# A change to a kernel

A Trainium2 kernel in raw Bass. Each change is traced through the code before it is run; then its result is given, and at the end why.

## The inputs

From the reference program:

~~~python
kernel_name = 'mk_adj_resnorm_d1_adj_r2_06c082'
_drawn_inputs = setup_inputs
def setup_inputs(seed: int=0):
    np.random.seed(seed)
    _w = jnp.asarray
    def _rec_inputs():
        import jax
        import jax.numpy as jnp
        _gk = jax.random.key(seed)
        x = -0.0002928 + 1 * jax.random.normal(jax.random.fold_in(_gk, 1), (8, 2048, 128), jnp.float32)
        _a = jax.random.bernoulli(jax.random.fold_in(_gk, 2), 0.0078125, (8, 2048, 2048))
        _a = jnp.logical_or(_a, jnp.eye(2048, dtype=bool))
        _af = _a.astype(jnp.float32)
        _af = _af * jax.random.uniform(jax.random.fold_in(_gk, 3), (8, 2048, 2048), jnp.float32, 0.05, 1)
        adj = _af
        return (x, adj)
    x, adj = _rec_inputs()
    def _L0_gnn_setup():
        import jax, jax.numpy as jnp
        import numpy as np
        ALPHA = 0.2
        MLP_ALPHA = 0.01
        EPS = 1e-05
        def leaky(x, a):
            return jnp.where(x >= 0, x, a * x)
        key = jax.random.key(seed)
        ks = jax.random.split(key, 12)
        B, N, FIN, FOUT, K = (4, 2048, 128, 128, 64)
        s = 0.05
        return {'h': jax.random.normal(ks[0], (B, N, FIN), jnp.float32), 'adj': jax.random.uniform(ks[1], (B, N, N), jnp.float32), 'W': jax.random.normal(ks[2], (FIN, FOUT), jnp.float32) * s, 'a': jax.random.normal(ks[3], (FOUT, 1), jnp.float32) * s, 'ln_g': jnp.ones((FOUT,), jnp.float32), 'ln_b': jnp.zeros((FOUT,), jnp.float32), 'W1': jax.random.normal(ks[4], (FOUT, FOUT), jnp.float32) * s, 'b1': jnp.zeros((FOUT,), jnp.float32), 'W2': jax.random.normal(ks[5], (FOUT, FOUT), jnp.float32) * s, 'b2': jnp.zeros((FOUT,), jnp.float32), 'W3': jax.random.normal(ks[6], (FOUT, FOUT), jnp.float32) * s, 'b3': jnp.zeros((FOUT,), jnp.float32), 'k': K}
    _L0_gnn_all = _L0_gnn_setup()
    _L0_gnn_in = {k: v for k, v in _L0_gnn_all.items() if k in ('W', 'a', 'ln_g', 'ln_b', 'W1', 'b1', 'W2', 'b2', 'W3', 'b3')}
    del _L0_gnn_all
    return {'x': x, 'adj': adj, 'L0_gnn_W': _L0_gnn_in['W'], 'L0_gnn_a': _L0_gnn_in['a'], 'L0_gnn_ln_g': _L0_gnn_in['ln_g'], 'L0_gnn_ln_b': _L0_gnn_in['ln_b'], 'L0_gnn_W1': _L0_gnn_in['W1'], 'L0_gnn_b1': _L0_gnn_in['b1'], 'L0_gnn_W2': _L0_gnn_in['W2'], 'L0_gnn_b2': _L0_gnn_in['b2'], 'L0_gnn_W3': _L0_gnn_in['W3'], 'L0_gnn_b3': _L0_gnn_in['b3']}
def setup_inputs(seed=0):
    import zlib
    import numpy as np
    out = dict(_drawn_inputs(seed))
    spreads = {'L0_gnn_ln_g': (1.0, 0.2),
     'L0_gnn_ln_b': (0.0, 0.1),
     'L0_gnn_b1': (0.0, 0.1),
     'L0_gnn_b2': (0.0, 0.1),
     'L0_gnn_b3': (0.0, 0.1)}
    factors = {'adj': 6.205, 'L0_gnn_a': 5.857}
    for name, (base, spread) in spreads.items():
        noise = np.random.default_rng([zlib.crc32(name.encode()), seed]).standard_normal(out[name].shape)
        drawn = base * np.exp(spread * noise) if base else spread * noise
        out[name] = jnp.asarray(drawn.astype(out[name].dtype))
    for name, factor in factors.items():
        out[name] = (out[name] * factor).astype(out[name].dtype)
    return out
~~~

## The kernel

This version passes the check below.

~~~python
import concourse.bass as bass
from concourse import mybir
from contextlib import ExitStack
B, N, F, BLK = 8, 2048, 128, 64
P = 128
TG = 4
ROWS = TG * P
GROUPS = B * N // ROWS
GPB = N // ROWS
BG = ROWS // BLK
EPS = 1e-5
SLOPE_E, SLOPE = 0.2, 0.01
FIRST, LAST = -3, GROUPS + 3
LOOP_FROM, LOOP_TO = 5, 29
class Group:
    def __init__(self, i, k):
        self.i, self.k = i, k
    def __add__(self, d):
        return Group(self.i, self.k + d)
    def __sub__(self, d):
        return Group(self.i, self.k - d)
    def real(self):
        return not isinstance(self.i, int) or 0 <= 4 * self.i + self.k < GROUPS
    def ring(self, size):
        return self.k % size
    def batch(self):
        return self.i + self.k // GPB
    def done(self, per=1):
        return self.i * (4 * per) + (self.k + 1) * per
    def dma_done(self, dmas=1):
        return (self.i + self.k // 4 + 1) * (16 * dmas)
def wait(eng, sem, group, per=1):
    if isinstance(group.i, int) and group.done(per) <= 0:
        return
    eng.wait_ge(sem, group.done(per))
def slots(eng, slot, late=0):
    for n in range(FIRST, LOOP_FROM - late):
        slot(Group(0, n))
    with eng.Fori(LOOP_FROM // 4, LOOP_TO // 4) as i:
        for k in range(4):
            slot(Group(i, LOOP_FROM % 4 + k - late))
    for n in range(LOOP_TO - late, LAST + 1):
        slot(Group(0, n))
def program(nc, x, adj, W, a, ln_g, ln_b, W1, b1, W2, b2, W3, b3, out):
    f32, bf16 = mybir.dt.float32, mybir.dt.bfloat16
    ALU, ACT, AX = mybir.AluOpType, mybir.ActivationFunctionType, mybir.AxisListType
    ctx = ExitStack()
    with ctx:
        def sb(name, shape, dt=f32):
            return ctx.enter_context(nc.sbuf_tensor(name, shape, dt))
        def ps(name, shape, dt=f32):
            return ctx.enter_context(nc.psum_tensor(name, shape, dt))
        def sem(name):
            return ctx.enter_context(nc.semaphore(name))
        W_sb, W1_sb, W2_sb, W3_sb = (sb(f"{n}_sb", [P, F]) for n in ("W", "W1", "W2", "W3"))
        a_sb, b1_sb, b2_sb = (sb(f"{n}_sb", [P, 1]) for n in ("a", "b1", "b2"))
        g_bc, b_bc, b3_bc = (sb(f"{n}_bc", [P, F]) for n in ("g", "b", "b3"))
        WT = sb("WT", [P, F])
        WW1 = sb("WW1", [P, F])
        wa_bc = sb("wa_bc", [P, F])
        a_wide = sb("a_wide", [P, P])
        Wc, W3c, b3c = sb("Wc", [P, F]), sb("W3c", [P, F]), sb("b3c", [P, F])
        wmean = sb("wmean", [P, 3])
        ident = sb("ident", [P, P])
        ones_f = sb("ones_f", [P, P])
        ones = sb("ones", [P, P], bf16)
        b3_hi, b3_mid, b3_lo = (sb(f"b3_{n}", [P, F], bf16) for n in ("hi", "mid", "lo"))
        b3_rest, b3_rest2 = sb("b3_rest", [P, F]), sb("b3_rest2", [P, F])
        b3_rows = sb("b3_rows", [P, TG, F], bf16)
        b3_sel = sb("b3_sel", [P, F])
        b3_sel2 = sb("b3_sel2", [P, F])
        eps = sb("eps", [P, 1])
        xt = [sb(f"x{i}", [P, TG, F]) for i in range(4)]
        at = [sb(f"adj{i}", [P, TG, BLK]) for i in range(4)]
        xw = [sb(f"xw{i}", [P, TG, F]) for i in range(2)]
        e_x = [sb(f"e_x{i}", [P, TG]) for i in range(2)]
        e_lk = [sb(f"e_lk{i}", [P, TG]) for i in range(2)]
        score = [sb(f"score{i}", [P, TG, BLK]) for i in range(2)]
        smax = [sb(f"smax{i}", [P, TG]) for i in range(2)]
        prob = [sb(f"prob{i}", [P, TG, BLK]) for i in range(2)]
        psum_ = [sb(f"probsum{i}", [P, TG]) for i in range(2)]
        pinv = [sb(f"probinv{i}", [P, TG]) for i in range(2)]
        pT = [sb(f"pT{i}", [P, TG, 2, BLK]) for i in range(2)]
        sx = [sb(f"sx{i}", [P, ROWS]) for i in range(2)]
        y1 = [sb(f"y1_{i}", [P, ROWS]) for i in range(2)]
        y2 = [sb(f"y2_{i}", [P, ROWS]) for i in range(2)]
        up1 = [sb(f"up1_{i}", [P, ROWS]) for i in range(2)]
        up2 = [sb(f"up2_{i}", [P, ROWS]) for i in range(2)]
        b1_up, b2_up = sb("b1_up", [P, 1]), sb("b2_up", [P, 1])
        b1_s, b2_s, b2_all, b2_wide = sb("b1_s", [P, 1]), sb("b2_s", [P, 1]), sb("b2_all", [P, 1]), sb("b2_wide", [P, P])
        junk = sb("junk", [P, 2, TG, F])
        ssq = [sb(f"ssq{i}", [P, TG]) for i in range(2)]
        u = [sb(f"u{i}", [P, TG, F]) for i in range(4)]
        t1 = [sb(f"t{i}", [P, TG, F]) for i in range(2)]
        r = [sb(f"r{i}", [P, TG, F]) for i in range(2)]
        stats = sb("stats", [P, 2, TG, 6])
        mv = [sb(f"mv{i}", [P, TG, 2]) for i in range(2)]
        o = [sb(f"o{i}", [P, TG, F]) for i in range(4)]
        small = lambda n: [[sb(f"{n}{j}{i}", [P, TG]) for i in range(2)] for j in range(2)]
        var, lnv, y0, y0sq, corr, rstd = (small(n) for n in ("var", "lnv", "y0_", "y0sq", "corr", "rstd"))
        nmr = [sb(f"nmr{i}", [P, TG]) for i in range(2)]
        pt_ps = [ps(f"pt_ps{i}", [P, 512]) for i in range(2)]
        sx_ps, y1_ps, y2_ps = ps("sx_ps", [P, 512]), ps("y1_ps", [P, 512]), ps("y2_ps", [P, 512])
        z_ps = [ps(f"z_ps{i}", [P, TG, F]) for i in range(2)]
        w_loaded = sem("w_loaded")
        const_made = sem("const_made")
        setup_pe = sem("setup_pe")
        setup_dve = sem("setup_dve")
        x_loaded = [sem(f"x_loaded{i}") for i in range(4)]
        adj_loaded = [sem(f"adj_loaded{i}") for i in range(4)]
        stored = [sem(f"stored{i}") for i in range(4)]
        xw_made = sem("xw_made")
        e_summed = sem("e_summed")
        e_made = sem("e_made")
        scaled = sem("scaled")
        max_made = sem("max_made")
        shifted = sem("shifted")
        exp_made = sem("exp_made")
        sum_made = sem("sum_made")
        inv_made = sem("inv_made")
        prob_made = sem("prob_made")
        transposed = sem("transposed")
        pT_made = sem("pT_made")
        sx_done = sem("sx_done")
        sx_made = sem("sx_made")
        l1_done = sem("l1_done")
        up1_made = sem("up1_made")
        up2_made = sem("up2_made")
        y1_made = sem("y1_made")
        l2_done = sem("l2_done")
        y2_made = sem("y2_made")
        z_done = sem("z_done")
        ssq_made = sem("ssq_made")
        u_made = sem("u_made")
        t_made = sem("t_made")
        r_made = sem("r_made")
        stats_made = sem("stats_made")
        mv_made = sem("mv_made")
        var_made, ln_made, y0_made, sq_made, corr_made, rstd_made = (
            [sem(f"{n}{j}") for j in range(2)]
            for n in ("var_made", "ln_made", "y0_made", "sq_made", "corr_made", "rstd_made"))
        nmr_made = sem("nmr_made")
        o_made = sem("o_made")
        x_flat = x.rearrange("b n f -> (b n) f")
        out_flat = out.rearrange("b n f -> (b n) f")
        def rows_of(flat, g):
            return bass.AP(tensor=flat.tensor, offset=g.i * (4 * ROWS * F) + g.k * (ROWS * F),
                           ap=[[F, P], [P * F, TG], [1, F]])
        def blocks_of(g, t):
            step = BLK * (N + 1)
            return bass.AP(tensor=adj.tensor, offset=g.batch() * (N * N) + ((g.k % GPB) * BG + t) * step,
                           ap=[[N, BLK], [2 * step, TG], [1, BLK]])
        def wide(v):
            return v[:, :].rearrange("p (s o) -> p s o", o=1).broadcast_to([P, TG, BLK])
        def each_tile(v):
            return v[:, :].rearrange("p (o f) -> p o f", o=1).broadcast_to([P, TG, F])
        block = ctx.enter_context(nc.Block())
        @block.sync
        def _(sync):
            def load(g):
                if not g.real():
                    return
                wait(sync, sx_done, g - 4)
                wait(sync, u_made, g - 4)
                sync.dma_start(xt[g.ring(4)][:, :, :], rows_of(x_flat, g)).then_inc(x_loaded[g.ring(4)], 16)
                wait(sync, scaled, g - 4)
                for t in range(2):
                    sync.dma_start(at[g.ring(4)][BLK * t:BLK * t + BLK, :, :],
                                   blocks_of(g, t)).then_inc(adj_loaded[g.ring(4)], 16)
            def slot(n):
                load(n + 4)
                g = n - 4
                if g.real():
                    wait(sync, o_made, g)
                    sync.dma_start(rows_of(out_flat, g), o[g.ring(4)][:, :, :]).then_inc(stored[g.ring(4)], 16)
            load(Group(0, 0))
            weights = [(W_sb, W), (a_sb, a), (W1_sb, W1), (W3_sb, W3), (W2_sb, W2)]
            for dst, src in weights:
                sync.dma_start(dst[:, :], src[:, :]).then_inc(w_loaded, 16)
            for dst, src in ((b1_sb, b1), (b2_sb, b2)):
                sync.dma_start(dst[:, :], src.rearrange("(p o) -> p o", o=1)).then_inc(w_loaded, 16)
            for dst, src in ((g_bc, ln_g), (b_bc, ln_b), (b3_bc, b3)):
                sync.dma_start(dst[:, :], src.rearrange("(o f) -> o f", o=1).broadcast_to([P, F])).then_inc(w_loaded, 16)
            slots(sync, slot, late=1)
            for k in range(4):
                sync.wait_ge(stored[k], 16 * (GROUPS // 4))
        @block.gpsimd
        def _(pool):
            pool.memset(ident[:, :], 0.0).then_inc(const_made, 1)
            pool.memset(ones_f[:, :], 1.0).then_inc(const_made, 1)
            pool.wait_ge(const_made, 1)
            pool.affine_select(out=ident[:, :], in_=ident[:, :], compare_op=ALU.not_equal, fill=1.0,
                               base=0, pattern=[[-1, P]], channel_multiplier=1).then_inc(const_made, 1)
            pool.memset(ones[:, :], 1.0).then_inc(const_made, 1)
            pool.memset(eps[:, :], EPS).then_inc(const_made, 1)
            pool.memset(b3_rows[:, :, :], 0.0).then_inc(const_made, 1)
            for i in range(2):
                pool.memset(pT[i][:, :, :, :], 0.0).then_inc(const_made, 1)
            pool.wait_ge(setup_dve, 3)
            def slot(n):
                g = n - 4
                if g.real():
                    wait(pool, r_made, g)
                    if not isinstance(g.i, int) or g.k >= 4:
                        pool.wait_ge(stored[g.ring(4)], (g - 4).dma_done())
                g = n + 1
                if g.real():
                    wait(pool, inv_made, g)
                    wait(pool, exp_made, g)
                    pool.tensor_tensor(prob[g.ring(2)][:, :, :], prob[g.ring(2)][:, :, :],
                                       wide(pinv[g.ring(2)]), ALU.mult).then_inc(prob_made, 1)
                g = n + 2
                if g.real():
                    pool.wait_ge(adj_loaded[g.ring(4)], g.dma_done(2))
                    wait(pool, e_made, g)
                    wait(pool, exp_made, g - 2)
                    pool.tensor_tensor(score[g.ring(2)][:, :, :], at[g.ring(4)][:, :, :],
                                       wide(e_lk[g.ring(2)]), ALU.mult).then_inc(scaled, 1)
                g = n + 3
                if g.real():
                    pool.wait_ge(x_loaded[g.ring(4)], g.dma_done())
                    wait(pool, e_summed, g - 2)
                    pool.tensor_tensor(xw[g.ring(2)][:, :, :], xt[g.ring(4)][:, :, :], each_tile(wa_bc),
                                       ALU.mult).then_inc(xw_made, 1)
                g = n + 2
                if g.real():
                    wait(pool, max_made, g)
                    wait(pool, scaled, g)
                    pool.tensor_tensor(score[g.ring(2)][:, :, :], score[g.ring(2)][:, :, :],
                                       wide(smax[g.ring(2)]), ALU.subtract).then_inc(shifted, 1)
                g = n - 4
                if g.real():
                    pool.wait_ge(const_made, 8)
                    wait(pool, rstd_made[1], g)
                    wait(pool, nmr_made, g)
                    for s in range(TG):
                        last = pool.tensor_scalar(o[g.ring(4)][:, s, :], r[g.ring(2)][:, s, :],
                                                  rstd[1][g.ring(2)][:, s:s + 1], nmr[g.ring(2)][:, s:s + 1],
                                                  op0=ALU.mult, op1=ALU.add)
                    last.then_inc(o_made, 1)
            slots(pool, slot)
        @block.vector
        def _(dve):
            dve.wait_ge(w_loaded, 16 * 10)
            dve.wait_ge(const_made, 8)
            V = nc.vector
            V.tensor_scalar(a_wide[:, :], ones_f[:, :], a_sb[:, 0:1], None, op0=ALU.mult).then_inc(setup_dve, 1)
            dve.wait_ge(setup_pe, 1)
            V.tensor_copy(WT[:, :], sx_ps[:, 0:P]).then_inc(setup_dve, 1)
            dve.wait_ge(setup_pe, 2)
            V.tensor_copy(wa_bc[:, :], y1_ps[:, 0:F]).then_inc(setup_dve, 1)
            dve.wait_ge(setup_pe, 3)
            V.tensor_copy(WW1[:, :], y2_ps[:, 0:F]).then_inc(setup_dve, 1)
            done = 4
            for j, (src, dst) in enumerate(((W_sb, Wc), (W3_sb, W3c), (b3_bc, b3c))):
                V.tensor_reduce(wmean[:, j:j + 1], src[:, :], op=ALU.add, axis=AX.X).then_inc(setup_dve, 1)
                dve.wait_ge(setup_dve, done + 1)
                V.tensor_scalar(wmean[:, j:j + 1], wmean[:, j:j + 1], 1.0 / F, None, op0=ALU.mult).then_inc(setup_dve, 1)
                dve.wait_ge(setup_dve, done + 2)
                V.tensor_scalar(dst[:, :], src[:, :], wmean[:, j:j + 1], None, op0=ALU.subtract).then_inc(setup_dve, 1)
                done += 3
            def then(instruction):
                nonlocal done
                instruction.then_inc(setup_dve, 1)
                done += 1
                dve.wait_ge(setup_dve, done)
            then(V.tensor_scalar(b1_up[:, :], b1_sb[:, :], 1 - SLOPE, None, op0=ALU.mult))
            then(V.tensor_scalar(b1_s[:, :], b1_sb[:, :], SLOPE, None, op0=ALU.mult))
            dve.wait_ge(setup_pe, 4)
            then(V.tensor_tensor(b2_all[:, :], b2_sb[:, :], y1_ps[:, F:F + 1], ALU.add))
            then(V.tensor_scalar(b2_up[:, :], b2_all[:, :], 1 - SLOPE, None, op0=ALU.mult))
            then(V.tensor_scalar(b2_s[:, :], b2_all[:, :], SLOPE, None, op0=ALU.mult))
            then(V.tensor_scalar(b2_wide[:, :], ones_f[:, :], b2_s[:, 0:1], None, op0=ALU.mult))
            dve.wait_ge(setup_pe, 5)
            then(V.tensor_tensor(b3c[:, :], b3c[:, :], y2_ps[:, F:2 * F], ALU.add))
            then(V.tensor_copy(b3_hi[:, :], b3c[:, :]))
            then(V.tensor_tensor(b3_rest[:, :], b3c[:, :], b3_hi[:, :], ALU.subtract))
            then(V.tensor_copy(b3_mid[:, :], b3_rest[:, :]))
            then(V.tensor_tensor(b3_rest2[:, :], b3_rest[:, :], b3_mid[:, :], ALU.subtract))
            then(V.tensor_copy(b3_lo[:, :], b3_rest2[:, :]))
            then(V.tensor_scalar(b3_sel[:, :], b3_hi[:, :], ident[:, 0:1], None, op0=ALU.mult))
            then(V.scalar_tensor_tensor(b3_sel2[:, :], b3_mid[:, :], ident[:, 1:2], b3_sel[:, :], op0=ALU.mult, op1=ALU.add))
            then(V.scalar_tensor_tensor(b3_sel[:, :], b3_lo[:, :], ident[:, 2:3], b3_sel2[:, :], op0=ALU.mult, op1=ALU.add))
            V.tensor_copy(b3_rows[:, :, :], each_tile(b3_sel)).then_inc(setup_dve, 1)
            def newton(j, g, step):
                q = g.ring(2)
                if step == 0:
                    wait(dve, y0_made[j], g)
                    V.tensor_tensor(y0sq[j][q][:, :], y0[j][q][:, :], y0[j][q][:, :], ALU.mult).then_inc(sq_made[j], 1)
                elif step == 1:
                    wait(dve, sq_made[j], g)
                    V.scalar_tensor_tensor(corr[j][q][:, :], y0sq[j][q][:, :], -0.5, var[j][q][:, :],
                                           op0=ALU.mult, op1=ALU.mult).then_inc(corr_made[j], 1)
                else:
                    wait(dve, corr_made[j], g)
                    V.scalar_tensor_tensor(rstd[j][q][:, :], corr[j][q][:, :], 1.5, y0[j][q][:, :],
                                           op0=ALU.add, op1=ALU.mult).then_inc(rstd_made[j], 1)
            def leaky(dst, src_ps, up):
                return V.scalar_tensor_tensor(dst[:, :], src_ps[:, :], SLOPE, up[:, :], op0=ALU.mult, op1=ALU.add)
            def slot(n):
                up, cur, prev, n1, n2 = n + 1, n, n - 1, n - 3, n - 4
                front, ahead = n + 2, n + 3
                if up.real():
                    q = up.ring(2)
                    wait(dve, exp_made, up)
                    V.tensor_reduce(psum_[q][:, :], prob[q][:, :, :], op=ALU.add, axis=AX.X).then_inc(sum_made, 1)
                if n1.real():
                    q = n1.ring(2)
                    wait(dve, ssq_made, n1, TG)
                    V.tensor_scalar(var[0][q][:, :], ssq[q][:, :], 1.0 / F, EPS, op0=ALU.mult,
                                    op1=ALU.add).then_inc(var_made[0], 1)
                    newton(0, n1, 0)
                if up.real():
                    q = up.ring(2)
                    wait(dve, sum_made, up)
                    V.reciprocal(pinv[q][:, :], psum_[q][:, :]).then_inc(inv_made, 1)
                if n1.real():
                    wait(dve, var_made[0], n1)
                    newton(0, n1, 1)
                if n2.real():
                    newton(1, n2, 0)
                if n1.real():
                    newton(0, n1, 2)
                if n2.real():
                    newton(1, n2, 1)
                if cur.real():
                    dve.wait_ge(x_loaded[cur.ring(4)], cur.dma_done())
                    wait(dve, r_made, cur - 4)
                    V.tensor_tensor(u[cur.ring(4)][:, :, :], xt[cur.ring(4)][:, :, :], each_tile(b_bc),
                                    ALU.add).then_inc(u_made, 1)
                if n2.real():
                    newton(1, n2, 2)
                if n1.real():
                    q = n1.ring(2)
                    wait(dve, rstd_made[0], n1)
                    wait(dve, r_made, n1 - 2)
                    for s in range(TG):
                        last = V.scalar_tensor_tensor(t1[q][:, s, :], z_ps[q][:, s, :], rstd[0][q][:, s:s + 1],
                                                      g_bc[:, :], op0=ALU.mult, op1=ALU.mult)
                    last.then_inc(t_made, 1)
                if prev.real():
                    q = prev.ring(2)
                    wait(dve, up2_made, prev)
                    wait(dve, z_done, prev - 2)
                    leaky(y2[q], y2_ps, up2[q]).then_inc(y2_made, 1)
                if n2.real():
                    q = n2.ring(2)
                    wait(dve, rstd_made[1], n2)
                    V.scalar_tensor_tensor(nmr[q][:, :], mv[q][:, :, 0], -1.0, rstd[1][q][:, :],
                                           op0=ALU.mult, op1=ALU.mult).then_inc(nmr_made, 1)
                if n1.real():
                    q = n1.ring(2)
                    wait(dve, t_made, n1)
                    wait(dve, u_made, n1)
                    wait(dve, o_made, n1 - 2)
                    V.tensor_tensor(r[q][:, :, :], t1[q][:, :, :], u[n1.ring(4)][:, :, :], ALU.add).then_inc(r_made, 1)
                if n1.real():
                    q = n1.ring(2)
                    wait(dve, r_made, n1)
                    wait(dve, mv_made, n1 - 2)
                    for s in range(TG):
                        last = V.bn_stats(stats[:, q, s, :], r[q][:, s, :])
                    last.then_inc(stats_made, 1)
                if front.real():
                    q = front.ring(2)
                    wait(dve, scaled, front)
                    wait(dve, shifted, front - 2)
                    V.tensor_reduce(smax[q][:, :], score[q][:, :, :], op=ALU.max, axis=AX.X).then_inc(max_made, 1)
                if cur.real():
                    q = cur.ring(2)
                    wait(dve, up1_made, cur)
                    wait(dve, l2_done, cur - 2)
                    leaky(y1[q], y1_ps, up1[q]).then_inc(y1_made, 1)
                if ahead.real():
                    q = ahead.ring(2)
                    wait(dve, e_summed, ahead)
                    wait(dve, scaled, ahead - 2)
                    V.scalar_tensor_tensor(e_lk[q][:, :], e_x[q][:, :], SLOPE_E, e_x[q][:, :],
                                           op0=ALU.mult, op1=ALU.max).then_inc(e_made, 1)
                if n1.real():
                    q = n1.ring(2)
                    dve.wait_ge(const_made, 8)
                    wait(dve, stats_made, n1)
                    wait(dve, nmr_made, n1 - 2)
                    for s in range(TG):
                        last = V.bn_aggr(mv[q][:, s, :], stats[:, q, s, :])
                    last.then_inc(mv_made, 1)
                    wait(dve, mv_made, n1)
                    V.tensor_scalar(var[1][q][:, :], mv[q][:, :, 1], EPS, None, op0=ALU.add).then_inc(var_made[1], 1)
            slots(dve, slot)
        @block.scalar
        def _(act):
            S = nc.scalar
            act.preload_act_table_set("natural_log_exp_and_others")
            act.wait_ge(w_loaded, 16 * 10)
            act.wait_ge(const_made, 8)
            act.wait_ge(setup_dve, 19)
            def root(j, g):
                q = g.ring(2)
                wait(act, var_made[j], g)
                S.activation(lnv[j][q][:, :], var[j][q][:, :], ACT.Ln).then_inc(ln_made[j], 1)
            def root_exp(j, g):
                q = g.ring(2)
                wait(act, ln_made[j], g)
                if j == 0:
                    wait(act, rstd_made[j], g - 2)
                S.activation(y0[j][q][:, :], lnv[j][q][:, :], ACT.Exp, scale=-0.5).then_inc(y0_made[j], 1)
            def squares(g, tiles):
                q = g.ring(2)
                wait(act, z_done, g)
                wait(act, var_made[0], g - 2)
                for s in tiles:
                    wait(act, ssq_made, g - 2, TG)
                    S.activation(junk[:, q, s, :], z_ps[q][:, s, :], ACT.Square,
                                 accum_out=ssq[q][:, s:s + 1]).then_inc(ssq_made, 1)
            def slot(n):
                front, up, prev, back, n2 = n + 2, n + 1, n - 1, n - 2, n - 4
                if n2.real():
                    root(1, n2)
                if back.real():
                    squares(back, (0, 1))
                if n2.real():
                    root_exp(1, n2)
                if n.real():
                    q = n.ring(2)
                    wait(act, sx_done, n)
                    wait(act, z_done, n - 2)
                    S.activation(sx[q][:, :], sx_ps[:, :], ACT.Copy).then_inc(sx_made, 1)
                if back.real():
                    squares(back, (2,))
                if prev.real():
                    q = prev.ring(2)
                    wait(act, l2_done, prev)
                    wait(act, y2_made, prev - 2)
                    S.activation(up2[q][:, :], y2_ps[:, :], ACT.Relu, bias=b2_up[:, 0:1],
                                 scale=1 - SLOPE).then_inc(up2_made, 1)
                if up.real():
                    q = up.ring(2)
                    wait(act, transposed, up)
                    wait(act, sx_done, up - 2)
                    for half in range(2):
                        for t in range(2):
                            last = S.activation(
                                pT[q][BLK * t:BLK * t + BLK, half:TG:2, t, :],
                                pt_ps[q][BLK * half:BLK * half + BLK, 0:2 * P].rearrange(
                                    "p (h t i) -> p h t i", h=2, t=2)[:, :, t, :], ACT.Copy)
                    last.then_inc(pT_made, 1)
                ahead = n + 3
                if ahead.real():
                    q = ahead.ring(2)
                    wait(act, xw_made, ahead)
                    wait(act, e_made, ahead - 2)
                    for s in range(TG):
                        last = S.activation(xw[q][:, s, :], xw[q][:, s, :], ACT.Identity, accum_out=e_x[q][:, s:s + 1])
                    last.then_inc(e_summed, 1)
                if n.real():
                    q = n.ring(2)
                    wait(act, l1_done, n)
                    wait(act, y1_made, n - 2)
                    S.activation(up1[q][:, :], y1_ps[:, :], ACT.Relu, bias=b1_up[:, 0:1],
                                 scale=1 - SLOPE).then_inc(up1_made, 1)
                if back.real():
                    squares(back, (3,))
                    q = back.ring(2)
                    wait(act, ssq_made, back, TG)
                    S.activation(lnv[0][q][:, :], ssq[q][:, :], ACT.Ln, scale=1.0 / F, bias=eps[:, 0:1]).then_inc(ln_made[0], 1)
                if front.real():
                    q = front.ring(2)
                    wait(act, shifted, front)
                    wait(act, transposed, front - 2)
                    S.activation(prob[q][:, :, :], score[q][:, :, :], ACT.Exp).then_inc(exp_made, 1)
                if back.real():
                    root_exp(0, back)
            slots(act, slot)
        @block.tensor
        def _(pe):
            T = nc.tensor
            pe.wait_ge(w_loaded, 16 * 10)
            pe.wait_ge(const_made, 3)
            T.transpose(sx_ps[:, 0:P], W_sb[:, :], ident[:, :]).then_inc(setup_pe, 1)
            pe.wait_ge(setup_dve, 2)
            T.matmul(y1_ps[:, 0:F], a_wide[:, :], WT[:, :], start=True, stop=True).then_inc(setup_pe, 1)
            T.matmul(y2_ps[:, 0:F], WT[:, :], W1_sb[:, :], start=True, stop=True).then_inc(setup_pe, 1)
            pe.wait_ge(setup_dve, 15)
            T.matmul(y1_ps[:, F:F + 1], W2_sb[:, :], b1_s[:, :], start=True, stop=True).then_inc(setup_pe, 1)
            pe.wait_ge(setup_dve, 19)
            T.matmul(y2_ps[:, F:2 * F], b2_wide[:, :], W3c[:, :], start=True, stop=True).then_inc(setup_pe, 1)
            def layer(out_ps, weights, rhs):
                return T.matmul(out_ps[:, :], weights[:, :], rhs[:, :], start=True, stop=True)
            def slot(n):
                up, prev = n + 1, n - 1
                if n.real():
                    q = n.ring(2)
                    wait(pe, pT_made, n)
                    pe.wait_ge(x_loaded[n.ring(4)], n.dma_done())
                    wait(pe, sx_made, n - 1)
                    if isinstance(n.i, int) and n.k == 0:
                        pe.wait_ge(setup_dve, 29)
                    for s in range(TG):
                        last = T.matmul(sx_ps[:, s * P:(s + 1) * P], xt[n.ring(4)][:, s, :],
                                        pT[q][:, s, :, :].rearrange("p t i -> p (t i)"), start=True, stop=True)
                    last.then_inc(sx_done, 1)
                if prev.real():
                    wait(pe, y1_made, prev)
                    wait(pe, y2_made, prev - 1)
                    layer(y2_ps, W2_sb, y1[prev.ring(2)]).then_inc(l2_done, 1)
                if up.real():
                    q = up.ring(2)
                    wait(pe, prob_made, up)
                    wait(pe, pT_made, up - 2)
                    for h in range(2):
                        last = T.transpose(pt_ps[q][:, h * P:(h + 1) * P],
                                           prob[q][:, 2 * h:2 * h + 2, :].rearrange("p t j -> p (t j)"), ident[:, :])
                    last.then_inc(transposed, 1)
                if n.real():
                    wait(pe, sx_made, n)
                    wait(pe, y1_made, n - 1)
                    layer(y1_ps, WW1, sx[n.ring(2)]).then_inc(l1_done, 1)
                if prev.real():
                    q = prev.ring(2)
                    wait(pe, t_made, prev - 2)
                    T.matmul(z_ps[q][:, :, :].rearrange("p s f -> p (s f)"), ones[:, :],
                             b3_rows[:, :, :].rearrange("p s f -> p (s f)"), start=True, stop=False)
                    for s in range(TG):
                        T.matmul(z_ps[q][:, s, :], sx[q][:, s * P:(s + 1) * P], Wc[:, :], start=False, stop=False)
                    wait(pe, y2_made, prev)
                    for s in range(TG):
                        last = T.matmul(z_ps[q][:, s, :], y2[q][:, s * P:(s + 1) * P], W3c[:, :], start=False,
                                        stop=s == TG - 1)
                    last.then_inc(z_done, 1)
            slots(pe, slot)
_NAMES = ["x", "adj"] + ["L0_gnn_" + n for n in ("W", "a", "ln_g", "ln_b", "W1", "b1", "W2", "b2", "W3", "b3")]
def kernel(**inputs):
    import numpy as np
    import concourse.bacc as bacc
    from concourse.bass_utils import run_bass_kernel_spmd
    nc = bacc.Bacc("TRN2", target_bir_lowering=False, num_devices=1)
    arrays, args = {}, []
    for name in _NAMES:
        array = np.ascontiguousarray(inputs[name])
        arrays[f"in_{name}"] = array
        args.append(nc.dram_tensor(f"in_{name}", array.shape, mybir.dt.from_np(array.dtype), kind="ExternalInput").ap())
    args.append(nc.dram_tensor("out", (B, N, F), mybir.dt.float32, kind="ExternalOutput").ap())
    program(nc, *args)
    done = run_bass_kernel_spmd(nc, [arrays], core_ids=[0])
    return done.results[0]["out"]
~~~

## The check

Each version is built for the chip and then run in the instruction-level simulator with its race detector on. The run must end, and the outputs must be finite and agree with the reference within bounds. A version can fail by a data race, a semaphore race, a deadlock, NaN or inf, wrong values, a read of memory that it has not written, or a refusal by the build. The simulator fills memory that was never written with NaN and refuses most reads of bytes that still belong to an earlier tile.

## Change 1, to the kernel above

~~~diff
--- before.py
+++ after.py
@@ -57,6 +57,7 @@
         g_bc, b_bc, b3_bc = (sb(f"{n}_bc", [P, F]) for n in ("g", "b", "b3"))
         WT = sb("WT", [P, F])
         WW1 = sb("WW1", [P, F])
+        W2T, W23 = sb("W2T", [P, F]), sb("W23", [P, F])
         wa_bc = sb("wa_bc", [P, F])
         a_wide = sb("a_wide", [P, P])
         Wc, W3c, b3c = sb("Wc", [P, F]), sb("W3c", [P, F]), sb("b3c", [P, F])
@@ -85,7 +86,6 @@
         y1 = [sb(f"y1_{i}", [P, ROWS]) for i in range(2)]
         y2 = [sb(f"y2_{i}", [P, ROWS]) for i in range(2)]
         up1 = [sb(f"up1_{i}", [P, ROWS]) for i in range(2)]
-        up2 = [sb(f"up2_{i}", [P, ROWS]) for i in range(2)]
         b1_up, b2_up = sb("b1_up", [P, 1]), sb("b2_up", [P, 1])
         b1_s, b2_s, b2_all, b2_wide = sb("b1_s", [P, 1]), sb("b2_s", [P, 1]), sb("b2_all", [P, 1]), sb("b2_wide", [P, P])
         junk = sb("junk", [P, 2, TG, F])
@@ -106,6 +106,7 @@
         const_made = sem("const_made")
         setup_pe = sem("setup_pe")
         setup_dve = sem("setup_dve")
+        setup_w2 = sem("setup_w2")
         x_loaded = [sem(f"x_loaded{i}") for i in range(4)]
         adj_loaded = [sem(f"adj_loaded{i}") for i in range(4)]
         stored = [sem(f"stored{i}") for i in range(4)]
@@ -125,7 +126,6 @@
         sx_made = sem("sx_made")
         l1_done = sem("l1_done")
         up1_made = sem("up1_made")
-        up2_made = sem("up2_made")
         y1_made = sem("y1_made")
         l2_done = sem("l2_done")
         y2_made = sem("y2_made")
@@ -247,6 +247,7 @@
             V.tensor_scalar(a_wide[:, :], ones_f[:, :], a_sb[:, 0:1], None, op0=ALU.mult).then_inc(setup_dve, 1)
             dve.wait_ge(setup_pe, 1)
             V.tensor_copy(WT[:, :], sx_ps[:, 0:P]).then_inc(setup_dve, 1)
+            V.tensor_copy(W2T[:, :], sx_ps[:, P:2 * P]).then_inc(setup_w2, 1)
             dve.wait_ge(setup_pe, 2)
             V.tensor_copy(wa_bc[:, :], y1_ps[:, 0:F]).then_inc(setup_dve, 1)
             dve.wait_ge(setup_pe, 3)
@@ -282,6 +283,8 @@
             then(V.scalar_tensor_tensor(b3_sel2[:, :], b3_mid[:, :], ident[:, 1:2], b3_sel[:, :], op0=ALU.mult, op1=ALU.add))
             then(V.scalar_tensor_tensor(b3_sel[:, :], b3_lo[:, :], ident[:, 2:3], b3_sel2[:, :], op0=ALU.mult, op1=ALU.add))
             V.tensor_copy(b3_rows[:, :, :], each_tile(b3_sel)).then_inc(setup_dve, 1)
+            dve.wait_ge(setup_pe, 6)
+            V.tensor_scalar(W23[:, :], y2_ps[:, 2 * F:3 * F], SLOPE, None, op0=ALU.mult).then_inc(setup_dve, 1)
             def newton(j, g, step):
                 q = g.ring(2)
                 if step == 0:
@@ -295,8 +298,6 @@
                     wait(dve, corr_made[j], g)
                     V.scalar_tensor_tensor(rstd[j][q][:, :], corr[j][q][:, :], 1.5, y0[j][q][:, :],
                                            op0=ALU.add, op1=ALU.mult).then_inc(rstd_made[j], 1)
-            def leaky(dst, src_ps, up):
-                return V.scalar_tensor_tensor(dst[:, :], src_ps[:, :], SLOPE, up[:, :], op0=ALU.mult, op1=ALU.add)
             def slot(n):
                 up, cur, prev, n1, n2 = n + 1, n, n - 1, n - 3, n - 4
                 front, ahead = n + 2, n + 3
@@ -338,11 +339,6 @@
                         last = V.scalar_tensor_tensor(t1[q][:, s, :], z_ps[q][:, s, :], rstd[0][q][:, s:s + 1],
                                                       g_bc[:, :], op0=ALU.mult, op1=ALU.mult)
                     last.then_inc(t_made, 1)
-                if prev.real():
-                    q = prev.ring(2)
-                    wait(dve, up2_made, prev)
-                    wait(dve, z_done, prev - 2)
-                    leaky(y2[q], y2_ps, up2[q]).then_inc(y2_made, 1)
                 if n2.real():
                     q = n2.ring(2)
                     wait(dve, rstd_made[1], n2)
@@ -369,8 +365,9 @@
                 if cur.real():
                     q = cur.ring(2)
                     wait(dve, up1_made, cur)
-                    wait(dve, l2_done, cur - 2)
-                    leaky(y1[q], y1_ps, up1[q]).then_inc(y1_made, 1)
+                    wait(dve, z_done, cur - 2)
+                    V.scalar_tensor_tensor(y1[q][:, :], y1_ps[:, :], SLOPE, up1[q][:, :],
+                                           op0=ALU.mult, op1=ALU.add).then_inc(y1_made, 1)
                 if ahead.real():
                     q = ahead.ring(2)
                     wait(dve, e_summed, ahead)
@@ -431,9 +428,9 @@
                 if prev.real():
                     q = prev.ring(2)
                     wait(act, l2_done, prev)
-                    wait(act, y2_made, prev - 2)
-                    S.activation(up2[q][:, :], y2_ps[:, :], ACT.Relu, bias=b2_up[:, 0:1],
-                                 scale=1 - SLOPE).then_inc(up2_made, 1)
+                    wait(act, z_done, prev - 2)
+                    S.activation(y2[q][:, :], y2_ps[:, :], ACT.Relu, bias=b2_up[:, 0:1],
+                                 scale=1 - SLOPE).then_inc(y2_made, 1)
                 if up.real():
                     q = up.ring(2)
                     wait(act, transposed, up)
@@ -477,7 +474,8 @@
             T = nc.tensor
             pe.wait_ge(w_loaded, 16 * 10)
             pe.wait_ge(const_made, 3)
-            T.transpose(sx_ps[:, 0:P], W_sb[:, :], ident[:, :]).then_inc(setup_pe, 1)
+            T.transpose(sx_ps[:, 0:P], W_sb[:, :], ident[:, :])
+            T.transpose(sx_ps[:, P:2 * P], W2_sb[:, :], ident[:, :]).then_inc(setup_pe, 1)
             pe.wait_ge(setup_dve, 2)
             T.matmul(y1_ps[:, 0:F], a_wide[:, :], WT[:, :], start=True, stop=True).then_inc(setup_pe, 1)
             T.matmul(y2_ps[:, 0:F], WT[:, :], W1_sb[:, :], start=True, stop=True).then_inc(setup_pe, 1)
@@ -485,6 +483,8 @@
             T.matmul(y1_ps[:, F:F + 1], W2_sb[:, :], b1_s[:, :], start=True, stop=True).then_inc(setup_pe, 1)
             pe.wait_ge(setup_dve, 19)
             T.matmul(y2_ps[:, F:2 * F], b2_wide[:, :], W3c[:, :], start=True, stop=True).then_inc(setup_pe, 1)
+            pe.wait_ge(setup_w2, 1)
+            T.matmul(y2_ps[:, 2 * F:3 * F], W2T[:, :], W3c[:, :], start=True, stop=True).then_inc(setup_pe, 1)
             def layer(out_ps, weights, rhs):
                 return T.matmul(out_ps[:, :], weights[:, :], rhs[:, :], start=True, stop=True)
             def slot(n):
@@ -495,7 +495,7 @@
                     pe.wait_ge(x_loaded[n.ring(4)], n.dma_done())
                     wait(pe, sx_made, n - 1)
                     if isinstance(n.i, int) and n.k == 0:
-                        pe.wait_ge(setup_dve, 29)
+                        pe.wait_ge(setup_dve, 30)
                     for s in range(TG):
                         last = T.matmul(sx_ps[:, s * P:(s + 1) * P], xt[n.ring(4)][:, s, :],
                                         pT[q][:, s, :, :].rearrange("p t i -> p (t i)"), start=True, stop=True)
@@ -504,6 +504,10 @@
                     wait(pe, y1_made, prev)
                     wait(pe, y2_made, prev - 1)
                     layer(y2_ps, W2_sb, y1[prev.ring(2)]).then_inc(l2_done, 1)
+                if n.real():
+                    wait(pe, sx_made, n)
+                    wait(pe, y1_made, n - 1)
+                    layer(y1_ps, WW1, sx[n.ring(2)]).then_inc(l1_done, 1)
                 if up.real():
                     q = up.ring(2)
                     wait(pe, prob_made, up)
@@ -512,10 +516,6 @@
                         last = T.transpose(pt_ps[q][:, h * P:(h + 1) * P],
                                            prob[q][:, 2 * h:2 * h + 2, :].rearrange("p t j -> p (t j)"), ident[:, :])
                     last.then_inc(transposed, 1)
-                if n.real():
-                    wait(pe, sx_made, n)
-                    wait(pe, y1_made, n - 1)
-                    layer(y1_ps, WW1, sx[n.ring(2)]).then_inc(l1_done, 1)
                 if prev.real():
                     q = prev.ring(2)
                     wait(pe, t_made, prev - 2)
@@ -523,6 +523,8 @@
                              b3_rows[:, :, :].rearrange("p s f -> p (s f)"), start=True, stop=False)
                     for s in range(TG):
                         T.matmul(z_ps[q][:, s, :], sx[q][:, s * P:(s + 1) * P], Wc[:, :], start=False, stop=False)
+                    for s in range(TG):
+                        T.matmul(z_ps[q][:, s, :], y1[q][:, s * P:(s + 1) * P], W23[:, :], start=False, stop=False)
                     wait(pe, y2_made, prev)
                     for s in range(TG):
                         last = T.matmul(z_ps[q][:, s, :], y2[q][:, s * P:(s + 1) * P], W3c[:, :], start=False,
~~~

### Trace

1. The diff, in order.
 - Buffers: `W2T` and `W23` added (512 B per partition each); both `up2` buffers removed (4 KiB per partition).
 - Semaphores: `setup_w2` added; `up2_made` removed.
 - DVE setup: a copy `sx_ps[:, P:2 * P]` to `W2T`; after `b3_rows`, a read of `y2_ps[:, 2 * F:3 * F]` into `W23`.
 - DVE loop: helper `leaky` and the `y2` block go; the `y1` block waits on `z_done` of cur-2 in place of `l2_done`.
 - ACT: Relu writes `y2`, waits `z_done` of prev-2, increments `y2_made`.
 - PE setup: a second transpose into bank `sx_ps`; a sixth matmul into bank `y2_ps`; the wait 29 becomes 30.
 - PE loop: the `l1` matmul moves ahead of the transposes; four `W23` matmuls join each `z_ps` group.

2. Algebra. Formerly `y2 = SLOPE*y2_ps + up2`, and z took `y2.T @ W3c`. The linear part is `SLOPE * y1.T @ (W2 @ W3c)`. The transpose gives `W2T = W2.T`, and `matmul(.., W2T, W3c)` computes lhsT.T @ rhs = `W2 @ W3c`, indexed [k, f]. DVE scales it by `SLOPE`. The loop matmul has lhsT `y1[k, row]` and rhs `W23[k, f]`. The constant part stays in `b3c` through `b2_wide`. The values agree with the reference formula.

3. Counts. `setup_dve`: 4 after `WW1`, 13 after the three means, 15 at `b1_s`, 19 at `b2_wide`, 20 at the `b3c` addition, 28 at the last `then`, 29 at `b3_rows`, 30 at `W23`. The W2T copy increments `setup_w2`, so the literals 2, 3, 15 and 19 keep their meaning. `setup_pe`: the first transpose has no increment and the second gives 1; then 2, 3, 4, 5, and 6 for the new product. Matmuls complete in program order by the Trainium skill's page on TensorE, so 1 covers both transposes.

4. Is `W2T` written before PE reads it? `pe.wait_ge(setup_w2, 1)` follows the copy's own completion. `W3c` is written at count 10, and PE has waited for 19. `W2_sb` is covered by the 160 on `w_loaded`. `W23` is read first in slot 1, after `pe.wait_ge(setup_dve, 30)` in slot 0. All closed.

5. Is the W2T read of `sx_ps` safe from later PE writes there? The next PE write to that bank is group 0's `sx_ps` matmul, behind 30 and behind `setup_w2`. Closed.

6. Does the sixth matmul share bank `y2_ps` with a DVE access? `y2_ps` is [P, 512] fp32, 2048 bytes, exactly one bank. PE issues:
 `T.matmul(y2_ps[:, F:2 * F], b2_wide...).then_inc(setup_pe, 1)` (count 5),
 `pe.wait_ge(setup_w2, 1)`,
 `T.matmul(y2_ps[:, 2 * F:3 * F], W2T...)`.
 DVE runs `dve.wait_ge(setup_pe, 5)` and then `V.tensor_tensor(b3c.., y2_ps[:, F:2 * F], ALU.add)`. `setup_w2` was raised just after `WT`, before count 3, so that wait is met long before. Nothing makes the sixth matmul wait for count 20, the completion of the `b3c` addition. Count 5 frees DVE to read columns 128..255 exactly while PE goes on to write columns 256..383 of the same bank on all four quadrants.

7. Do disjoint columns excuse it? The Trainium skill's PSUM page says collisions go by bank × 32-partition quadrant, with disjoint columns colliding too, and that hardware does not arbitrate. Both operands span 128 partitions, so every quadrant is shared. The earlier writes to this bank were fenced: the fifth matmul has `pe.wait_ge(setup_dve, 19)`, after `WW1` was copied at 4; the `y1_ps` column write waits 15, after `wa_bc` at 3. The new matmul alone lacks such a wait. The pair is unordered, and the schedule puts the two back to back.

8. Does `start=True` on the sixth matmul spoil columns 128..255? It clears bits in the bank, not data. A checker blind to banks would therefore see right values there.

9. Loop, `y1` ring. `y1[q]` is read by the l2 matmul and by the `W23` matmuls, both before `last.then_inc(z_done, 1)`. DVE writes group n after `wait(dve, z_done, cur - 2)`. For n = 2 that is count 1, from group 0's z. Closed.

10. Loop, `y2` and `y2_ps`. ACT writes `y2[q]` after `z_done` of prev-2, whose matmuls were its readers. PE rewrites `y2_ps` after `wait(pe, y2_made, prev - 1)`, now raised by ACT, the sole reader of that bank. DVE's `W23` read comes before any DVE slot, and l2 of group 0 needs `y1_made` 1, later on the DVE queue. Closed.

11. Deadlock by the new order? Slot 10: PE runs sx 10, l2 9, l1 10 (needs `sx_made` 10), transposes 11, z 9 (needs `t_made` of group 7 and `y2_made` of group 9). ACT copies sx 10 after `z_done` 8 (PE slot 9), writes y2 9 after l2, then pT 11, then `up1` 10 after l1. DVE reaches t1 of group 7 (`n1`), whose squares were ACT slot 9, then `y1` 10 needing `z_done` 8. No cycle. In slots -3 to 0, missing groups are skipped by `real()`; at slot 32, prev = 31 still gets l2, y2 and z, with `z_done` 29 already raised. Loop slots use `Group(i, 1+k)`, and negative offsets give valid counts.

12. Operands. ACT Relu reads fp32 PSUM and writes fp32 SBUF; the transposes are fp32 128×128 into 512 aligned bytes; `W23` comes from one PSUM input. In the z group the new matmuls are `start=False, stop=False` inside an open group. Legal. SBUF shrinks by 3 KiB.

13. Weighing. Values, counts and the loop ordering hold. One access remains open: the `W23` setup matmul writing bank `y2_ps` against DVE's `b3c` read, with only `setup_w2` between, which does not order them. It is met once, in setup, before any group. The forecast is a PSUM bank conflict; the doubt is only whether the detector counts disjoint columns of one bank.

Verdict before the run: it fails with a data race (chance of passing: 30 in 100).

### Result

The version failed with a data race.

~~~text
PsumBankConflict: PSUM bank conflict (core 0): DVE READ(y2_ps) and the earlier PE WRITE(y2_ps) both use PSUM bank 4, partitions 0-31, and nothing orders them: the earlier instruction is PE instruction #7 and engine DVE is only synchronized with PE instructions through #6.
Prior Instruction I-1941 :  PE Matmult wait:S[setup_w2]>=1 out=[dt.float32@y2_ps_set+256:[[512, 128], [1, 128]]] in=[dt.float32@W3c_set:[[128, 128], [1, 128]], dt.float32@W2T_set:[[128, 128], [1, 128]]] start_tensor_calc=True stop_tensor_calc=True tile_size=(128, 128) tile_position=(0, 0)  update:S[setup_pe]++1
Current Instruction I-598 : DVE TensorTensor wait:S[setup_pe]>=5 out=[dt.float32@b3c_set:[[128, 128], [1, 128]]] in=[dt.float32@b3c_set:[[128, 128], [1, 128]], dt.float32@y2_ps_set+128:[[512, 128], [1, 128]]] op=AluOpType.add  update:S[setup_dve]++1
~~~

## Trying a fix

Step 6 found this fault. PE #7 is the sixth matmul, writing `y2_ps_set+256`; I-598 is the `b3c` addition reading `y2_ps_set+128`. Its `setup_pe` wait for 5 reaches only #6. PE must wait for `setup_dve` 20 before #7.

~~~diff
--- before.py
+++ after.py
@@ -485,4 +485,5 @@
             T.matmul(y2_ps[:, F:2 * F], b2_wide[:, :], W3c[:, :], start=True, stop=True).then_inc(setup_pe, 1)
             pe.wait_ge(setup_w2, 1)
+            pe.wait_ge(setup_dve, 20)
             T.matmul(y2_ps[:, 2 * F:3 * F], W2T[:, :], W3c[:, :], start=True, stop=True).then_inc(setup_pe, 1)
             def layer(out_ps, weights, rhs):
~~~

`b2_wide` is count 19 and the `b3c` addition is 20, so the added wait puts the sixth matmul after that read. DVE reaches 20 needing only `setup_pe` 5, which PE raises beforehand, and needs 6 only after count 29: no cycle. No later literal shifts and no space is used. The remaining doubt is a loop fault hidden until now, in the moved `y2` Relu or the `W23` matmuls. Chance of passing: 91 in 100.

The patched version passed the check.

The run confirms the added wait, untested on a chip. It cures the fault by ordering the conflicting pair, and gives up only the overlap of the `W23` product with the `b3c` addition. "the sixth matmul" is the fifth `T.matmul` in setup, the sixth `setup_pe` increment. "PE must wait" is too strong: DVE could wait for `setup_pe` 6 before the addition, or the product could use `pt_ps[1]`, whose first loop write follows `setup_dve` 30.

## Why change 1 failed

By the Trainium skill's PSUM page, accesses of two engines at the same time collide by bank and 32-partition quadrant, whatever the columns. Before the change, the next PE write to `y2_ps` after the `b3c` read was group 0's l2 matmul, behind `setup_dve` 29. On a chip, the page reports an error status and mostly wrong data for an overlapping VectorE read, which could corrupt `b3c`.

The trace in hindsight. Step 6 decided it, and step 7 supplied the bank and quadrant rule. A label slips: the "sixth matmul" of steps 1, 6 and 8 is the fifth setup matmul and the sixth instruction to raise `setup_pe`; step 7's "fifth matmul" is likewise the fourth. Step 7 also lists the `y1_ps` column write among the writes to "this bank"; `y1_ps` fills a bank of its own. The counts of step 3 hold on a recount. The first result settles step 13's doubt: the detector does count disjoint columns of one bank. The patched version's pass shows no second failure in the check from the loop reordering or the `y1` and `y2` rings of steps 9 to 11.

To carry over. When a matmul is added into a PSUM bank and quadrant that another engine reads or writes, in whatever columns, check that one of the two accesses waits for the other's completion: a semaphore that only guards the matmul's operand does not order the bank.
